# A change to a kernel

A Trainium2 kernel in Tile for eight cores. Each change is traced through the code before it is run; then its result is given, and at the end why.

## The inputs

From the reference program:

~~~python
kernel_name = 'mk_cond_seq_d2_seqx_r4_ef5251'
~~~

The reference program's inputs, by name, type and shape, before any split over the cores:

~~~text
x: bfloat16 [64, 64, 256]
cond_1024: bfloat16 [64, 256]
L0_cond_W_qkv: bfloat16 [256, 768]
L0_cond_b_qkv: bfloat16 [768]
L0_cond_W_proj: bfloat16 [256, 256]
L0_cond_b_proj: bfloat16 [256]
L0_cond_W_fc1: bfloat16 [256, 1024]
L0_cond_b_fc1: bfloat16 [1024]
L0_cond_W_fc2: bfloat16 [1024, 256]
L0_cond_b_fc2: bfloat16 [256]
L0_cond_W_ada: bfloat16 [256, 1536]
L0_cond_b_ada: bfloat16 [1536]
L1_cond_w_proj: bfloat16 [512, 256]
L1_cond_b_proj: bfloat16 [512]
L1_cond_rms_weight: bfloat16 [256]
~~~

## The kernel

This version passes the check below.

~~~python
import concourse.tile as tile
from concourse import mybir
BF = mybir.dt.bfloat16
F32 = mybir.dt.float32
U32 = mybir.dt.uint32
ALU = mybir.AluOpType
ACT = mybir.ActivationFunctionType
AX = mybir.AxisListType
NT = 4
MAGIC = 12582912.0
def input_shard_spec():
    dp = ("core_a", "core_b", "hbm")
    return {"x": (dp, None, None), "cond_1024": (dp, None)}
def kernel(tc: tile.TileContext, ins: dict, outs: list) -> None:
    nc = tc.nc
    V, S, T, G = nc.vector, nc.scalar, nc.tensor, nc.gpsimd
    out = outs[0]
    ET = mybir.EngineType
    with tc.sbuf_pool(name="const", bufs=1) as cp, tc.sbuf_pool(name="work", bufs=3) as wp, tc.psum_pool(
        name="ps", bufs=4
    ) as pp, tc.psum_pool(name="psl", bufs=1) as pl:
        def ps(shape, dt=F32):
            return pp.tile(shape, dt, name="s")
        every = [cp.tile([128, 8, 256], BF, name=f"every{t}") for t in range(NT)]
        with tc.collective(
            replica_groups=[list(range(8))], shared_outs=[e[:] for e in every], sems=NT
        ) as cc, tc.manual_schedule(engines={ET.PE, ET.Activation, ET.DVE, ET.Pool, ET.SP}):
            c_sb = cp.tile([8, 256], BF, name="c_sb")
            nc.sync.dma_start(out=c_sb[:], in_=ins["cond_1024"][:, :])
            w_ada = cp.tile([128, 2, 1536], BF, name="w_ada")
            ada_in = ins["L0_cond_W_ada"][:, :].rearrange("(k p) f -> p k f", p=128)
            nc.sync.dma_start(out=w_ada[:, :, 0:512], in_=ada_in[:, :, 0:512])
            x_sb = cp.tile([128, NT, 256], BF, name="x_sb")
            xin = ins["x"][:, :, :].rearrange("(t b) n f -> (b n) t f", b=2)
            nc.sync.dma_start(out=x_sb[:, 0:2, :], in_=xin[:, 0:2, :])
            def load_w(name, cols, kt, eng=nc.sync):
                w = cp.tile([128, kt, cols], BF, name="w_" + name)
                eng.dma_start(out=w[:], in_=ins[name][:, :].rearrange("(k p) f -> p k f", p=128))
                return w
            def load_row(name, n, eng):
                r = cp.tile([1, n], BF, name="r_" + name)
                eng.dma_start(out=r[:], in_=ins[name][:].unsqueeze(0))
                return r
            r_ada = load_row("L0_cond_b_ada", 1536, nc.scalar)
            r_qkv = load_row("L0_cond_b_qkv", 768, nc.scalar)
            w_qkv = load_w("L0_cond_W_qkv", 768, 2)
            nc.sync.dma_start(out=x_sb[:, 2:4, :], in_=xin[:, 2:4, :])
            nc.sync.dma_start(out=w_ada[:, :, 512:1536], in_=ada_in[:, :, 512:1536])
            w_pr = load_w("L0_cond_W_proj", 256, 2)
            w_l1 = load_w("L1_cond_w_proj", 256, 4)
            w_f1 = load_w("L0_cond_W_fc1", 1024, 2)
            w_f2 = load_w("L0_cond_W_fc2", 256, 8)
            ident = cp.tile([128, 128], BF, name="ident")
            V.memset(ident[:], 1.0)
            G.affine_select(
                out=ident[:], in_=ident[:], pattern=[[-1, 128]], base=0, channel_multiplier=1,
                compare_op=ALU.is_equal, fill=0.0,
            )
            busy = cp.tile([128, 512], BF, name="busy")
            V.memset(busy[:].bitcast(U32), 0)
            def keep_warm(n, cols=512):
                p = ps([128, 512])
                for _ in range(n):
                    T.matmul(p[:, 0:cols], busy[:, 0:128], busy[:, 0:cols], start=True, stop=True)
            ones = cp.tile([1, 8], BF, name="ones")
            V.memset(ones[:], 1.0)
            twos = cp.tile([1, 8], BF, name="twos")
            V.memset(twos[:], 2.0)
            mhalf = cp.tile([128, 4], F32, name="mhalf")
            V.memset(mhalf[:], -0.5)
            ones32 = cp.tile([128, 128], F32, name="ones32")
            V.memset(ones32[:], 1.0)
            keep_warm(8)
            nm = [cp.tile([128, 128], BF, name=f"nm{i}") for i in range(2)]
            for n in nm:
                V.memset(n[:].bitcast(U32), 0)
            pb = cp.tile([128, 256], BF, name="pb")
            b1 = cp.tile([128, 1024], BF, name="b1")
            b2 = cp.tile([128, 256], BF, name="b2")
            V.memset(b1[:].bitcast(U32), 0)
            sel = cp.tile([128, 8, 64], BF, name="sel")
            for r in range(2):
                rr = slice(64 * r, 64 * r + 64)
                G.tensor_copy(sel[rr, :, :], ident[rr, 64 * r : 64 * r + 8].unsqueeze(2).to_broadcast([64, 8, 64]))
            vbf = cp.tile([128, NT * 544], BF, name="vbk")
            vbk = vbf[:].rearrange("p (t b j a d) -> p t b j a d", t=NT, b=2, j=8, a=2, d=17)
            G.memset(vbf[:].bitcast(U32), 0)
            for par in range(2):
                G.memset(vbk[64 * par : 64 * par + 64, :, :, :, par, 16:17].rearrange("p t b j o -> p (t b j) o"), 1.0)
            mv1 = cp.tile([128, NT, 2], F32, name="mv1")
            rs1 = cp.tile([128, NT], F32, name="rs1")
            def ln1_stats(ts):
                for t in ts:
                    st = wp.tile([128, 6], F32, name="st")
                    V.bn_stats(st[:], x_sb[:, t, :])
                    V.bn_aggr(mv1[:, t, :], st[:])
                a, b = ts[0], ts[-1] + 1
                ve = wp.tile([128, NT], F32, name="ve1")
                V.tensor_scalar(ve[:, a:b], mv1[:, a:b, 1], 1e-6, None, op0=ALU.add)
                G.tensor_tensor(rs1[:, a:b], ve[:, a:b], mhalf[:, a:b], op=ALU.pow)
            gate = cp.tile([128, NT, 2, 256], BF, name="gate")
            ab = cp.tile([128, NT, 2, 256], BF, name="ab")
            def token_rows(dst, rows):
                for t in range(NT):
                    for b in range(2):
                        i = 2 * t + b
                        nc.sync.dma_start(
                            out=dst[64 * b : 64 * b + 64, t, :, :].rearrange("p g f -> p (g f)"),
                            in_=rows[i : i + 1, :, :].rearrange("p g f -> p (g f)").unsqueeze(1).to_broadcast([1, 64, 512]),
                        )
            K = {}
            def bias_T(p, row, two, ms):
                for i, m in enumerate(ms):
                    T.matmul(
                        p[:, i, :], row[:, 128 * m : 128 * m + 128], two[:], start=(i == 0), stop=False,
                        skip_group_check=True,
                    )
            def main_T(p, w, rhs, ms):
                for i, m in enumerate(ms):
                    for k in range(2):
                        T.matmul(
                            p[:, i, :], w[:, k, 128 * m : 128 * m + 128], rhs[:, k, :], start=False, stop=(k == 1),
                            skip_group_check=True,
                        )
            def setup():
                th = cp.tile([8, 256], F32, name="th")
                S.activation(th[:], c_sb[:], ACT.Tanh, scale=0.5)
                sil = cp.tile([8, 256], BF, name="sil")
                V.scalar_tensor_tensor(sil[:], th[:], 1.0, c_sb[:], op0=ALU.add, op1=ALU.mult)
                mask = cp.tile([128, 4], F32, name="mask")
                V.tensor_reduce(
                    mask[:], ident[:].rearrange("p (r v i) -> p v r i", r=2, v=4), axis=AX.XY, op=ALU.add
                )
                K["mask"] = mask
                pa = ps([128, 4, 8])
                bias_T(pa, r_ada, twos, [2, 3, 0, 1])
                p = ps([128, 2, 8], BF)
                for k in range(2):
                    T.transpose(p[:, k, :], sil[:, 128 * k : 128 * k + 128], ident[0:8, 0:8])
                silT = cp.tile([128, 2, 8], BF, name="silT")
                S.copy(silT[:], p[:])
                ln1_stats([0, 1])
                main_T(pa, w_ada, silT, [2, 3, 0, 1])
                s1p = cp.tile([128, 2, 8], F32, name="s1p")
                V.tensor_scalar(s1p[:], pa[:, 0:2, :], 0.5, 1.0, op0=ALU.mult, op1=ALU.add)
                sh1 = cp.tile([128, 2, 8], BF, name="sh1")
                V.tensor_scalar(sh1[:], pa[:, 2:4, :], 0.5, None, op0=ALU.mult)
                K["s1p"] = s1p
                yield
                p = ps([128, 4, 8])
                bias_T(p, r_qkv, ones, [0, 1, 4, 5])
                main_T(p, w_qkv, sh1, [0, 1, 4, 5])
                qb = cp.tile([128, 2, 8], F32, name="qb")
                V.tensor_copy(qb[:], p[:, 0:2, :])
                vb = cp.tile([128, 2, 8], BF, name="vb")
                V.tensor_copy(vb[:], p[:, 2:4, :])
                K["qb"] = qb
                ln1_stats([2, 3])
                r_pr = load_row("L0_cond_b_proj", 256, nc.scalar)
                r_f1 = load_row("L0_cond_b_fc1", 1024, nc.scalar)
                G.memset(pb[:].bitcast(U32), 0)
                G.memset(b2[:].bitcast(U32), 0)
                G.dma_start(out=b2[0:8, :], in_=ins["L0_cond_b_fc2"][:].partition_broadcast(8))
                bl1 = cp.tile([8, 512], BF, name="bl1")
                G.dma_start(out=bl1[:], in_=ins["L1_cond_b_proj"][:].partition_broadcast(8))
                rms8 = cp.tile([8, 256], BF, name="rms8")
                G.dma_start(out=rms8[:], in_=ins["L1_cond_rms_weight"][:].partition_broadcast(8))
                yield
                grow = cp.tile([8, 2, 256], BF, name="grow")
                p = ps([8, 2, 256])
                for i, c0 in enumerate([512, 1280]):
                    T.matmul(
                        p[:, i, :], twos[:], r_ada[:, c0 : c0 + 256], start=(i == 0), stop=False, skip_group_check=True
                    )
                for i, c0 in enumerate([512, 1280]):
                    for k in range(2):
                        T.matmul(
                            p[:, i, :], silT[:, k, :], w_ada[:, k, c0 : c0 + 256], start=False, stop=(k == 1),
                            skip_group_check=True,
                        )
                S.activation(grow[:], p[:], ACT.Copy, scale=0.5)
                token_rows(gate, grow)
                wabs = cp.tile([128, 1], F32, name="wabs")
                wjunk = cp.tile([128, 1024], BF, name="wjunk")
                S.activation(wjunk[:], w_l1[:].rearrange("p m k -> p (m k)"), ACT.Abs, accum_out=wabs[:])
                yield
                p = ps([8, 256])
                T.matmul(p[:], ones[:], r_pr[:], start=True, stop=False)
                for k in range(2):
                    T.matmul(p[:], vb[:, k, :], w_pr[:, k, :], start=False, stop=(k == 1))
                V.tensor_copy(pb[0:8, :], p[:])
                yield
                p = ps([128, 4, 8])
                bias_T(p, r_ada, twos, [6, 7, 8, 9])
                main_T(p, w_ada, silT, [6, 7, 8, 9])
                s2p = cp.tile([128, 2, 8], F32, name="s2p")
                V.tensor_scalar(s2p[:], p[:, 2:4, :], 0.5, 1.0, op0=ALU.mult, op1=ALU.add)
                sh2 = cp.tile([128, 2, 8], BF, name="sh2")
                V.tensor_scalar(sh2[:], p[:, 0:2, :], 0.5, None, op0=ALU.mult)
                K["s2p"] = s2p
                p = ps([128, 1])
                T.matmul(p[:], ones32[:], wabs[:], start=True, stop=True)
                wmean = cp.tile([128, 1], F32, name="wmean")
                V.tensor_scalar(wmean[:], p[:], 1.0 / 131072.0, 1e-5, op0=ALU.mult, op1=ALU.max)
                wsc = cp.tile([128, 1], F32, name="wsc")
                V.reciprocal(wsc[:], wmean[:])
                wr = cp.tile([128, 1024], F32, name="wr")
                wq = cp.tile([128, 4, 256], BF, name="wq")
                G.tensor_scalar(wr[:], w_l1[:].rearrange("p m k -> p (m k)"), wsc[:], MAGIC, op0=ALU.mult, op1=ALU.add)
                yield
                for h in range(2):
                    f = slice(512 * h, 512 * h + 512)
                    p = ps([8, 512])
                    T.matmul(p[:], ones[:], r_f1[:, f], start=True, stop=False)
                    for k in range(2):
                        T.matmul(p[:], sh2[:, k, :], w_f1[:, k, f], start=False, stop=(k == 1))
                    S.copy(b1[0:8, f], p[:])
                    if h == 0:
                        G.tensor_scalar(wr[:], wr[:], MAGIC, 1.0, op0=ALU.subtract, op1=ALU.min)
                        yield
                G.tensor_scalar(wq[:].rearrange("p m k -> p (m k)"), wr[:], -1.0, None, op0=ALU.max)
                cmx = cp.tile([8, 1], F32, name="cmx")
                V.tensor_reduce(cmx[:], c_sb[:], axis=AX.X, op=ALU.max, apply_absolute_value=True)
                cinv = cp.tile([8, 1], F32, name="cinv")
                V.tensor_scalar(cinv[:], cmx[:], 1e-5, 1.0 / 127.0, op0=ALU.max, op1=ALU.mult)
                csc = cp.tile([8, 1], F32, name="csc")
                V.reciprocal(csc[:], cinv[:])
                fac = cp.tile([8, 1], F32, name="fac")
                V.tensor_tensor(fac[:], cinv[:], wmean[0:8, :], op=ALU.mult)
                cr = cp.tile([8, 256], F32, name="cr")
                G.tensor_scalar(cr[:], c_sb[:], csc[:], MAGIC, op0=ALU.mult, op1=ALU.add)
                G.tensor_scalar(cr[:], cr[:], MAGIC, 127.0, op0=ALU.subtract, op1=ALU.min)
                cq = cp.tile([8, 256], BF, name="cq")
                G.tensor_scalar(cq[:], cr[:], -128.0, None, op0=ALU.max)
                yield
                wqT = cp.tile([128, 2, 512], BF, name="wqT")
                for k in range(2):
                    p = ps([128, 512], BF)
                    for m in range(4):
                        T.transpose(p[:, 128 * m : 128 * m + 128], wq[:, m, 128 * k : 128 * k + 128], ident[:])
                    S.copy(wqT[:, k, :], p[:])
                p = ps([128, 2, 8], BF)
                for k in range(2):
                    T.transpose(p[:, k, :], cq[:, 128 * k : 128 * k + 128], ident[0:8, 0:8])
                cqT = cp.tile([128, 2, 8], BF, name="cqT")
                V.tensor_copy(cqT[:], p[:])
                yield
                p = ps([8, 512])
                for k in range(2):
                    T.matmul(p[:], cqT[:, k, :], wqT[:, k, :], start=(k == 0), stop=(k == 1))
                emb = cp.tile([8, 512], F32, name="emb")
                V.scalar_tensor_tensor(emb[:], p[:], fac[:], bl1[:], op0=ALU.mult, op1=ALU.add)
                arow = cp.tile([8, 2, 256], BF, name="arow")
                G.tensor_scalar(emb[:, 0:256], emb[:, 0:256], 1.0, None, op0=ALU.add)
                G.tensor_tensor(arow[:, 0, :], emb[:, 0:256], rms8[:], op=ALU.mult)
                G.tensor_copy(arow[:, 1, :], emb[:, 256:512])
                token_rows(ab, arow)
                yield
            def transpose256(z):
                p = ps([128, 2, 128], BF)
                for k in range(2):
                    T.transpose(p[:, k, :], z[:, 128 * k : 128 * k + 128], ident[:])
                return p
            def modT(z, sc, t):
                p = transpose256(z)
                h = wp.tile([128, 2, 128], BF, name="hT")
                V.tensor_tensor(
                    h[:].rearrange("p k (b n) -> p k b n", b=2),
                    p[:].rearrange("p k (b n) -> p k b n", b=2),
                    sc[:, :, 2 * t : 2 * t + 2].unsqueeze(3).to_broadcast([128, 2, 2, 64]),
                    op=ALU.mult,
                )
                return h
            of = out[:, :, :].rearrange("(r t b) n f -> t (b n) r f", r=8, b=2)
            def ln1_z(t):
                z = cp.tile([128, 256], BF, name=f"z{t}")
                zeng = V if t == 0 else G
                zeng.tensor_scalar(
                    z[:], x_sb[:, t, :], mv1[:, t, 0:1], rs1[:, t : t + 1], op0=ALU.subtract, op1=ALU.mult
                )
                return z
            def run_tile(t):
                hT = modT(zs[t], K["s1p"], t)
                yield
                pq = ps([128, 4, 128])
                for m in range(4):
                    for k in range(2):
                        T.matmul(
                            pq[:, m, :], w_qkv[:, k, 128 * m : 128 * m + 128], hT[:, k, :],
                            start=(k == 0), stop=(k == 1),
                        )
                qT = wp.tile([128, 2, 128], BF, name="qT")
                V.tensor_tensor(
                    qT[:].rearrange("p m (b n) -> p m b n", b=2),
                    pq[:, 0:2, :].rearrange("p m (b n) -> p m b n", b=2),
                    K["qb"][:, :, 2 * t : 2 * t + 2].unsqueeze(3).to_broadcast([128, 2, 2, 64]),
                    op=ALU.add,
                )
                kv = wp.tile([128, 2, 2, 4, 64], BF, name="kv")
                for v in range(4):
                    S.activation(
                        kv[:, :, :, v, :].rearrange("p m b n -> p (m b) n"),
                        pq[:, 2:4, :].rearrange("p m (b n) -> p (m b) n", n=64), ACT.Copy,
                        scale=K["mask"][:, v : v + 1],
                    )
                pv = ps([128, 2, 8, 16])
                for b in range(2):
                    for k in range(2):
                        for par in range(2):
                            wv = w_qkv[:, k, 512:768].rearrange("p (j a d) -> p j a d", a=2, d=16)[:, :, par, :]
                            T.matmul(
                                pv[64 * par : 64 * par + 64, b, :, :], hT[:, k, 64 * b : 64 * b + 64], wv,
                                start=(k == 0), stop=(k == 1),
                            )
                for par in range(2):
                    pr = slice(64 * par, 64 * par + 64)
                    S.copy(vbk[pr, t, :, :, par, 0:16], pv[pr, :, :, :])
                yield
                A = pl.tile([128, 2, 512], F32, name="A")
                for mt in range(2):
                    for r in range(2):
                        for b in range(2):
                            rr = slice(64 * r, 64 * r + 64)
                            tb = slice(64 * b, 64 * b + 64)
                            T.matmul(
                                A[tb, r, 256 * mt : 256 * mt + 256], qT[rr, mt, tb],
                                kv[rr, mt, b, :, :].rearrange("p v n -> p (v n)"),
                                start=(mt == 0), stop=(mt == 1), skip_group_check=True,
                            )
                n = nm[t % 2]
                with nc.allow_low_precision("the row maximum rounded to bf16"):
                    V.tensor_reduce(
                        n[:].rearrange("p (r c) -> p r c", r=2)[:, :, 0:8],
                        A[:].rearrange("p r (h m) -> p r h m", m=64), axis=AX.X, op=ALU.max, negate=True,
                    )
                B = pl.tile([128, 2, 4, 128], F32, name="B")
                for mt in range(2):
                    for vp in range(2):
                        for b in range(2):
                            for r in range(2):
                                rr = slice(64 * r, 64 * r + 64)
                                tb = slice(64 * b, 64 * b + 64)
                                T.matmul(
                                    B[:, r, 2 * mt + vp, tb],
                                    kv[rr, mt, b, 2 * vp : 2 * vp + 2, :].rearrange("p v n -> p (v n)"), qT[rr, mt, tb],
                                    start=(mt + vp + b == 0), stop=False, skip_group_check=True,
                                )
                yield
                pn = ps([128, 128], BF)
                T.transpose(pn[:], n[:], ident[:])
                nmT = wp.tile([128, 128], BF, name="nmT")
                V.tensor_copy(nmT[:], pn[:])
                yield
                for c in range(4):
                    for r in range(2):
                        rr = slice(64 * r, 64 * r + 64)
                        T.matmul(
                            B[:, r, c, :], sel[rr, 2 * c : 2 * c + 2, :].rearrange("p v n -> p (v n)"), nmT[rr, :],
                            start=False, stop=(c == 3), skip_group_check=True,
                        )
                E = wp.tile([128, 8, 128], BF, name="E")
                S.activation(
                    E[:].rearrange("p c n -> p (c n)"), B[:].rearrange("p r c n -> p (r c n)"), ACT.Exp, scale=0.25
                )
                yield
                po = ps([128, 8, 2, 17])
                for j in range(8):
                    mt, r, vp = j // 4, (j // 2) % 2, j % 2
                    c = 4 * r + 2 * mt + vp
                    for b in range(2):
                        tb = slice(64 * b, 64 * b + 64)
                        T.matmul(po[tb, j, :, :], E[:, c, tb], vbk[:, t, b, j, :, :], start=True, stop=True)
                rec = wp.tile([128, 8, 2], F32, name="rec")
                V.reciprocal(rec[:], po[:, :, :, 16])
                o = wp.tile([128, 256], BF, name="o")
                V.tensor_tensor(
                    o[:].rearrange("p (j a d) -> p j a d", a=2, d=16), po[:, :, :, 0:16],
                    rec[:].unsqueeze(3).to_broadcast([128, 8, 2, 16]), op=ALU.mult,
                )
                yield
                p = transpose256(o)
                oT = wp.tile([128, 2, 128], BF, name="oT")
                S.copy(oT[:], p[:])
                yield
                tok = sel[:, 2 * t : 2 * t + 2, :].rearrange("p b n -> p (b n)")
                p = ps([128, 256])
                T.matmul(p[:], tok, pb[:], start=True, stop=False)
                for k in range(2):
                    T.matmul(p[:], oT[:, k, :], w_pr[:, k, :], start=False, stop=(k == 1))
                x2 = wp.tile([128, 256], BF, name="x2", bufs=4)
                gp = wp.tile([128, 256], BF, name="gp")
                V.tensor_tensor(gp[:], p[:], gate[:, t, 0, :], op=ALU.mult)
                G.tensor_tensor(x2[:], gp[:], x_sb[:, t, :], op=ALU.add)
                yield
                st = wp.tile([128, 6], F32, name="st")
                V.bn_stats(st[:], x2[:])
                mv = wp.tile([128, 2], F32, name="mv")
                V.bn_aggr(mv[:], st[:])
                ve = wp.tile([128, 2], F32, name="ve")
                V.tensor_scalar(ve[:, 0:1], mv[:, 1:2], 1e-6, None, op0=ALU.add)
                G.tensor_tensor(ve[:, 1:2], ve[:, 0:1], mhalf[:, 0:1], op=ALU.pow)
                yield
                z = wp.tile([128, 256], BF, name="z2")
                V.tensor_scalar(z[:], x2[:], mv[:, 0:1], ve[:, 1:2], op0=ALU.subtract, op1=ALU.mult)
                hT = modT(z, K["s2p"], t)
                yield
                g = wp.tile([128, 8, 128], BF, name="g")
                p = pl.tile([128, 8, 128], F32, name="A" if t % 2 == 0 else "B")
                for h in range(2):
                    for m in range(4 * h, 4 * h + 4):
                        f = slice(128 * m, 128 * m + 128)
                        T.matmul(p[:, m, :], b1[:, f], tok, start=True, stop=False)
                        for k in range(2):
                            T.matmul(p[:, m, :], w_f1[:, k, f], hT[:, k, :], start=False, stop=(k == 1))
                    hs = slice(4 * h, 4 * h + 4)
                    S.activation(g[:, hs, :], p[:, hs, :], ACT.Gelu_apprx_tanh)
                yield
                p = ps([128, 256])
                T.matmul(p[:], tok, b2[:], start=True, stop=False)
                for m in range(8):
                    T.matmul(p[:], g[:, m, :], w_f2[:, m, :], start=False, stop=(m == 7))
                gp = wp.tile([128, 256], BF, name="gp2")
                V.tensor_tensor(gp[:], p[:], gate[:, t, 1, :], op=ALU.mult)
                x3 = wp.tile([128, 256], BF, name="x3")
                V.tensor_tensor(x3[:], gp[:], x2[:], op=ALU.add)
                sq = wp.tile([128, 256], BF, name="sq")
                ms = wp.tile([128, 3], F32, name="ms")
                S.activation(sq[:], x3[:], ACT.Square, scale=1.0 / 16.0, accum_out=ms[:, 0:1])
                yield
                xa = wp.tile([128, 256], BF, name="xa")
                V.tensor_tensor(xa[:], x3[:], ab[:, t, 0, :], op=ALU.mult)
                V.tensor_scalar(ms[:, 1:2], ms[:, 0:1], 1e-6, None, op0=ALU.add)
                G.tensor_tensor(ms[:, 2:3], ms[:, 1:2], mhalf[:, 0:1], op=ALU.pow)
                yield
                mine = wp.tile([128, 256], BF, name="mine", bufs=4)
                V.scalar_tensor_tensor(mine[:], xa[:], ms[:, 2:3], ab[:, t, 1, :], op0=ALU.mult, op1=ALU.add)
                inc = cc.remote_dma_broadcast_einops(
                    every[t][:], mine[:], remote_sem=cc.sems[t], repeat="R p f -> S p R f"
                )
                cc.wait_inc(cc.sems[t], inc, acquire=[every[t][:]])
                nc.sync.dma_start(out=of[t], in_=every[t][:])
                yield
            st = setup()
            next(st)
            zs = [ln1_z(0)]
            gens = [run_tile(t) for t in range(NT)]
            next(gens[0])
            next(st)
            zs += [ln1_z(t) for t in (1, 2, 3)]
            for k in range(1, 20):
                for t in (range(NT) if k != 10 else reversed(range(NT))):
                    if 0 <= k - 2 * t < 14:
                        next(gens[t])
                next(st, None)
~~~

## The check

Each version is built for the chip and then run in the instruction-level simulator with its race detector on. The run must end, and the outputs must be finite and agree with the reference within bounds. A version can fail by a data race, a semaphore race, a deadlock, NaN or inf, wrong values, a read of memory that it has not written, or a refusal by the build. The simulator fills memory that was never written with NaN and refuses most reads of bytes that still belong to an earlier tile. Tile gives a tile its slot at its first write; tiles of one tag take their slots in the order in which the code first writes them, while other ready work may be reordered; a deadlock over slots is found when the kernel is built.

## Change 1, to the kernel above

~~~diff
--- before.py
+++ after.py
@@ -448,7 +448,7 @@
             next(st)
             zs += [ln1_z(t) for t in (1, 2, 3)]
             for k in range(1, 20):
-                for t in (range(NT) if k != 10 else reversed(range(NT))):
+                for t in reversed(range(NT)):
                     if 0 <= k - 2 * t < 14:
                         next(gens[t])
                 next(st, None)
~~~

### Trace

1. One hunk. The inner loop's order becomes `for t in reversed(range(NT))` for every k, where before only k = 10 ran high tile first. No buffer, shape, semaphore or tag is renamed. What moves is program order among the tiles' segments inside one k. The places it can touch are the shared `nm` buffers, the rotating tags of `wp` (bufs=3), tag "s" of `pp` (bufs=4), and tags "A" and "B" of `pl` (bufs=1).

2. Segment numbers. `next(gens[0])` before the loop runs tile 0's segment 0. In the loop, tile t runs segment k − 2t. Counting yields: 0 is hT; 1 is qkv and pv; 2 is A, `n` and the first part of B; 3 is nmT; 4 is the rest of B and E; 5 is po; 6 is oT; 7 is x2; 8 is stats; 9 is z2 and hT; 10 is the gelu; 11 is fc2; 12 is xa; 13 is the broadcast. First trips: k = 1 runs t0 segment 1 only. k = 2 runs t1 segment 0, then t0 segment 2. k = 3 runs t1 segment 1, then t0 segment 3. k = 4 runs t2 segment 0, t1 segment 2, then t0 segment 4. The last, k = 19, runs t3 segment 13 alone.

3. Does any segment now read a Python value or constant too early? `zs` 1 to 3 are appended before the loop. `K["s1p"]`, `K["mask"]` and `K["qb"]` come from the two `next(st)` calls before it. `K["s2p"]` is set by the setup step at the end of k = 3 and first read in segment 9 at k = 9. `next(st, None)` still follows all tiles of a k, so none of these moves.

4. `nm[t % 2]`: t0 writes nm[0] at k = 2 and transposes it at k = 3; t2 writes it at k = 6. t1 and t3 use nm[1] at k = 4/5 and 8/9. No same-k pair exists, so the order is unaffected.

5. Tag "s": each `ps` tile that the generators take is written and drained inside a single segment, for example `pq` by qT and kv, `po` by `rec` and `o`. None lives across a yield, so swapping whole segments leaves the four-slot rotation satisfiable.

6. `wp` tags that cross a yield: kv and qT go from segment 1 to 2, E from 4 to 5, mv and ve from 8 to 9, ms from 11 to 13. Tiles are two k apart. For ms at k = 13, t1 segment 11 now takes its tile before t0 segment 13 reads its own: two live against three slots. `x2`, alive for segments 7 to 11, has bufs=4 for four tiles. No shortage here.

7. Tag "A", one slot: attention A is written and reduced inside segment 2 at k = 2, 4, 6, 8; the gelu tile for even t is written and read inside segment 10 at k = 10 and 14. Lifetimes stay disjoint.

8. Tag "B", one slot: B(t) is first written in segment 2 with `start=(mt + vp + b == 0), stop=False`. It is still needed in segment 4, by the `sel`/`nmT` matmuls with `stop=(c == 3)` and by the Exp that reads `B[:]`. So B0 lives from k = 2 to k = 4, and B1 is first written at k = 4, in the same k. Forward order issued t0 segment 4 first, then t1 segment 2. Now t1 segment 2 comes first.

9. Can the slot be released in time? PE program order at k = 4 is: t1's A matmuls, t1's B matmuls, and later t0's `B[:, r, c, :]` matmuls with `sel`. B1's first matmul needs B0's slot, whose release needs t0's Exp. That Exp needs t0's four `c` rounds on PE, and those stand behind B1's matmul.

10. Could PE take t0's ready matmuls first? `tc.manual_schedule(engines={ET.PE, ET.Activation, ET.DVE, ET.Pool, ET.SP})` names PE, so the written order is kept. The Trainium skill's TensorE page says matmuls start and complete in program order, only weight loads being pulled ahead. Nothing breaks the cycle: B1 write → B0 release → Exp0 → B0 matmuls → B1 write.

11. The pattern recurs at k = 6 (t2 over t1) and k = 8 (t3 over t2). At k = 10, reversed already before, t3 segment 4 has no successor in segment 2, and t0's gelu takes A. At k = 12 t1's gelu takes B, after E3 at k = 10. Those are harmless.

12. Weighing: the single slot of tag "B" gives a certain cycle at k = 4, before any value could be wrong. The slot wait would prevent an overwrite, so neither a race nor a stale read should come first. The forecast is a deadlock, most likely found at build.

Verdict before the run: it deadlocks (chance of passing: 4 in 100).

### Result

The version deadlocked.

~~~text
concourse.bass_interp.DeadlockException: Deadlock detected!
Tile B_421 (needed by I-422, InstMatmult from kernel.py::343) is waiting for a slot of tag 'B' (without tag= or offset=, a tile's tag is its name) of pool 'psl' (bufs=1); all of that tag's slots are held by B_327.
If the tiles on a line above must be live at the same time, raise bufs= for their tag or give some of them another tag.
Core 0, ins I-423, InstMatmult from kernel.py::343 deadlocked waiting for instruction I-422, InstMatmult from kernel.py::343 to start in instruction I-423
Core 0, ins I-424, InstMatmult from kernel.py::343 deadlocked waiting for instruction I-422, InstMatmult from kernel.py::343 to start in instruction I-424
Core 0, ins I-426, InstMatmult from kernel.py::343 deadlocked waiting for instruction I-423, InstMatmult from kernels/tile_own_b
~~~

## Trying a fix

Steps 8 to 10 found this: B_421 is tile 1's B at k = 4, and B_327 is tile 0's, holding the only slot of tag 'B'. A repair must run segment 4 before the next tile's segment 2; the banks are all taken, so bufs= of tag 'B' cannot rise while the other tags keep their slots.

~~~diff
--- before.py
+++ after.py
@@ -449,5 +449,5 @@
             zs += [ln1_z(t) for t in (1, 2, 3)]
             for k in range(1, 20):
-                for t in reversed(range(NT)):
+                for t in sorted(reversed(range(NT)), key=lambda t: k - 2 * t != 4):
                     if 0 <= k - 2 * t < 14:
                         next(gens[t])
~~~

The stable sort puts the tile in segment 4 first and leaves the others descending, so at k = 4, 6 and 8 the Exp that frees B precedes the next B in program order. At k = 10 nothing changes. Every other slot is then released by instructions written before its next taker, and the three-slot tags crossing a yield hold at most two live tiles. The small remaining risk is a race that the new order exposes elsewhere. Chance of passing: 94 in 100.

The patched version passed the check.

The run confirms that putting the tile in segment 4 first passes the check; it was not run on a chip. The patch cures the fault and gives up descending order at k = 4, 6 and 8 for that tile only. "A repair must run segment 4 before the next tile's segment 2" is too strong: by the code, moving B's first loop behind segment 2's `yield` would also separate the lifetimes. That was not run.

## Why change 1 failed

A tile of a single-slot tag can be first written only after the last use of the tile that holds the slot. Where an engine keeps written order, the instructions that lead to that last use must therefore not stand behind the new first write on it. The rule comes from the check's terms and the code, and the message's slot wait agrees. Before the change, forward order at k = 4, 6 and 8 put the Exp that frees tag "B" ahead of the next tile's first write of it.

On a chip. The build stops while the instructions are being ordered, so no program exists and nothing reaches a chip.

The trace in hindsight. The forecast was right, by the true cause. Steps 8 and 9 decided it.

Step 6 is incomplete. It gives "tags that cross a yield" as kv, qT, E, mv, ve and ms, plus x2. The code also carries hT (0 to 1 and 9 to 10), nmT (3 to 4), o (5 to 6), oT (6 to 7), g (10 to 11), x3 (11 to 12) and xa (12 to 13). The fault does not turn on them, and the patched version passed with those tags as they were.

Step 10 took the meaning of `manual_schedule` from its name; the message's I-423 waiting for I-422 "to start" supports it. Step 12's doubt about when the stop comes is settled: during ordering in the build.

To carry over. When a change reorders interleaved tile generators, check each tag whose tiles live across yields. Wherever all its slots are held, the instructions that lead to the release of a slot must not stand behind the first write of the tile that needs it, on an engine that keeps written order.
